# First full raw-Bass kernel for two residual-norm graph layers: fused layer-0 sweep over column panels, overlapped layer-norm hand-over, and three tiled Chebyshev sweeps

A Trainium2 kernel in raw Bass, reviewed for correctness before it was run.

## The reference

~~~python
import numpy as np
import jax
import jax.numpy as jnp
def _softmax(x, axis=-1):
    return jax.nn.softmax(x, axis=axis)
def _gelu(x):
    return jax.nn.gelu(x, approximate=True)
def _silu(x):
    return jax.nn.silu(x)
def _sigmoid(x):
    return jax.nn.sigmoid(x)
def _layernorm(x, axis=-1, eps=1e-05):
    m = jnp.mean(x, axis=axis, keepdims=True)
    v = jnp.var(x, axis=axis, keepdims=True)
    return (x - m) / jnp.sqrt(v + eps)
def _scatter_add(tgt, idx, src, axis=0):
    return tgt.at[idx].add(src)
def _segment_sum(src, seg, n):
    return jax.ops.segment_sum(src, seg, n)
kernel_name = 'mk_adj_resnorm_d2_adj_r2_eb8da8'
def setup_inputs(seed: int=0):
    np.random.seed(seed)
    _w = jnp.asarray
    def _rec_inputs():
        import jax
        import jax.numpy as jnp
        _gk = jax.random.key(seed)
        x = 0.0001732 + 1 * jax.random.normal(jax.random.fold_in(_gk, 1), (5120, 64), jnp.float32)
        _a = jax.random.bernoulli(jax.random.fold_in(_gk, 2), 0.0015625, (5120, 5120))
        _af = _a.astype(jnp.float32)
        _af = _af * jax.random.uniform(jax.random.fold_in(_gk, 3), (5120, 5120), jnp.float32, 0.05, 0.02)
        adj = _af
        return (x, adj)
    x, adj = _rec_inputs()
    def _L0_gnn_setup():
        import jax, jax.numpy as jnp
        import numpy as np
        N_USERS = 2048
        N_ITEMS = 3072
        EMB = 64
        LN_EPS = 1e-05
        key = jax.random.key(seed)
        ks = jax.random.split(key, 10)
        N = N_USERS + N_ITEMS
        ego = jax.random.normal(ks[0], (N, EMB), jnp.float32)
        adj = (jax.random.uniform(ks[1], (N, N), jnp.float32) < 0.01).astype(jnp.float32) * 0.02
        xav = float(np.sqrt(6.0 / (EMB + EMB)))
        W_u = jax.random.uniform(ks[2], (EMB, EMB), jnp.float32, -xav, xav)
        W_i = jax.random.uniform(ks[3], (EMB, EMB), jnp.float32, -xav, xav)
        diag_u = jax.random.uniform(ks[4], (N_USERS,), jnp.float32, 0.99, 1.01)
        diag_i = jax.random.uniform(ks[5], (N_ITEMS,), jnp.float32, 0.99, 1.01)
        par_u = jax.random.uniform(ks[6], (2,), jnp.float32, 0.0, 0.99)
        par_i = jax.random.uniform(ks[7], (2,), jnp.float32, 0.0, 0.99)
        ln_gamma = jnp.ones((EMB,), jnp.float32)
        ln_beta = jnp.zeros((EMB,), jnp.float32)
        return {'ego_embeddings': ego, 'adj': adj, 'W_u': W_u, 'diag_u': diag_u, 'par_u': par_u, 'W_i': W_i, 'diag_i': diag_i, 'par_i': par_i, 'ln_gamma': ln_gamma, 'ln_beta': ln_beta}
    _L0_gnn_all = _L0_gnn_setup()
    _L0_gnn_in = {k: v for k, v in _L0_gnn_all.items() if k in ('W_u', 'diag_u', 'par_u', 'W_i', 'diag_i', 'par_i', 'ln_gamma', 'ln_beta')}
    del _L0_gnn_all
    def _L1_gnn_setup():
        import jax, jax.numpy as jnp
        import numpy as np
        N, IN_F, OUT_F, K = (8192, 64, 64, 4)
        key = jax.random.key(seed)
        k1, k2, k3 = jax.random.split(key, 3)
        x = jax.random.normal(k1, (N, IN_F), dtype=jnp.float32)
        L_scaled = jax.random.normal(k2, (N, N), dtype=jnp.float32) / np.sqrt(N)
        fan_in, fan_out = (K * IN_F, OUT_F)
        bound = np.sqrt(6.0 / (fan_in + fan_out))
        weight = jax.random.uniform(k3, (K, IN_F, OUT_F), dtype=jnp.float32, minval=-bound, maxval=bound)
        bias = jnp.zeros((OUT_F,), dtype=jnp.float32)
        return {'x': x, 'L_scaled': L_scaled, 'weight': weight, 'bias': bias}
    _L1_gnn_all = _L1_gnn_setup()
    _L1_gnn_in = {k: v for k, v in _L1_gnn_all.items() if k in ('weight', 'bias')}
    del _L1_gnn_all
    return {'x': x, 'adj': adj, 'L0_gnn_W_u': _L0_gnn_in['W_u'], 'L0_gnn_diag_u': _L0_gnn_in['diag_u'], 'L0_gnn_par_u': _L0_gnn_in['par_u'], 'L0_gnn_W_i': _L0_gnn_in['W_i'], 'L0_gnn_diag_i': _L0_gnn_in['diag_i'], 'L0_gnn_par_i': _L0_gnn_in['par_i'], 'L0_gnn_ln_gamma': _L0_gnn_in['ln_gamma'], 'L0_gnn_ln_beta': _L0_gnn_in['ln_beta'], 'L1_gnn_weight': _L1_gnn_in['weight'], 'L1_gnn_bias': _L1_gnn_in['bias']}
def reference(x, adj, L0_gnn_W_u, L0_gnn_diag_u, L0_gnn_par_u, L0_gnn_W_i, L0_gnn_diag_i, L0_gnn_par_i, L0_gnn_ln_gamma, L0_gnn_ln_beta, L1_gnn_weight, L1_gnn_bias):
    import jax
    import jax.numpy as jnp
    def _L0_gnn_ref(ego_embeddings, adj, W_u, diag_u, par_u, W_i, diag_i, par_i, ln_gamma, ln_beta):
        import jax, jax.numpy as jnp
        import numpy as np
        N_USERS = 2048
        N_ITEMS = 3072
        EMB = 64
        LN_EPS = 1e-05
        nu = diag_u.shape[0]
        res = ego_embeddings
        ego_u = ego_embeddings[:nu]
        ego_i = ego_embeddings[nu:]
        u = par_u[0] * par_u[1] * (diag_u[:, None] * ego_u @ W_u) + ego_u
        i = par_i[0] * par_i[1] * (diag_i[:, None] * ego_i @ W_i) + ego_i
        e = jnp.concatenate([u, i], axis=0)
        h = adj @ (adj.T @ e)
        mu = jnp.mean(h, axis=-1, keepdims=True)
        var = jnp.var(h, axis=-1, keepdims=True)
        out = (h - mu) * jax.lax.rsqrt(var + LN_EPS) * ln_gamma + ln_beta + res
        return out
    def _L1_gnn_ref(x, L_scaled, weight, bias):
        import jax, jax.numpy as jnp
        import numpy as np
        N, IN_F, OUT_F, K = (8192, 64, 64, 4)
        Tx_prev2 = x
        Tx_prev1 = L_scaled @ x
        out = Tx_prev2 @ weight[0]
        if K > 1:
            out = out + Tx_prev1 @ weight[1]
        for k in range(2, K):
            Tx_curr = 2.0 * (L_scaled @ Tx_prev1) - Tx_prev2
            out = out + Tx_curr @ weight[k]
            Tx_prev2, Tx_prev1 = (Tx_prev1, Tx_curr)
        return out + bias
    x = _layernorm(x + _L0_gnn_ref(x, adj, L0_gnn_W_u, L0_gnn_diag_u, L0_gnn_par_u, L0_gnn_W_i, L0_gnn_diag_i, L0_gnn_par_i, L0_gnn_ln_gamma, L0_gnn_ln_beta), axis=-1)
    x = _layernorm(x + _L1_gnn_ref(x, adj, L1_gnn_weight, L1_gnn_bias), axis=-1)
    return x
_drawn_inputs = setup_inputs
def setup_inputs(seed=0):
    import zlib
    import numpy as np
    out = dict(_drawn_inputs(seed))
    spreads = {'L0_gnn_ln_gamma': (1.0, 0.2), 'L0_gnn_ln_beta': (0.0, 0.1), 'L1_gnn_bias': (0.0, 0.1)}
    factors = {'L0_gnn_diag_u': 8.0, 'L0_gnn_W_i': 6.213, 'L0_gnn_diag_i': 8.0}
    for name, (base, spread) in spreads.items():
        noise = np.random.default_rng([zlib.crc32(name.encode()), seed]).standard_normal(out[name].shape)
        drawn = base * np.exp(spread * noise) if base else spread * noise
        out[name] = jnp.asarray(drawn.astype(out[name].dtype))
    for name, factor in factors.items():
        out[name] = (out[name] * factor).astype(out[name].dtype)
    return out
~~~

## The kernel

A first version; none has passed the check yet.

The kernel computes both graph layers and their layer norms in one program on five engines with hand-placed semaphores. Layer 0 streams `adj` once in 256-column panels, forms `adj.T @ e` for one panel while transposing and multiplying the previous one, and keeps all of `h` in five PSUM banks. The last panel is drained segment by segment, so that the norms on the vector and scalar engines overlap the remaining tensor work and the first tiles of the next layer. Layer 1 runs three sweeps over 512x512 tiles transposed on the vector engine; it uses new rows as soon as they exist to shorten the later sweeps, and it forms the output from stored sums.

~~~python
from contextlib import ExitStack
import concourse.bass as bass
from concourse import mybir
F32 = mybir.dt.float32
BF16 = mybir.dt.bfloat16
ALU = mybir.AluOpType
ACT = mybir.ActivationFunctionType
AX = mybir.AxisListType.X
P = 128
H = 64
PH = 2 * H
Q32 = 32
BANK = 512
PW = 256
PB = PW // P
NQ = P // Q32
EPS = 1e-5
RAW = 4
TURNED = 2
DMA = 16
def resnorm_chebyshev(nc, x, adj, W_u, diag_u, par_u, W_i, diag_i, par_i, gamma, beta, weight, bias, out):
    N = adj.shape[0]
    NU = diag_u.shape[0]
    NB = N // P
    NG = N // BANK
    NJ = N // PW
    GB = BANK // P
    NS = NG // 2
    SB = 2 * GB
    UB = NU // P
    assert x.shape[1] == H and N % (2 * BANK) == 0 and NU % P == 0 and NG % 2 == 0 and NJ % 2 == 0
    assert (2 * NG) % RAW == 0 and (2 * NG) % TURNED == 0
    with ExitStack() as ctx:
        def sb(name, shape, dt=F32):
            return ctx.enter_context(nc.sbuf_tensor(name, shape, dt))
        def sem(name):
            return ctx.enter_context(nc.semaphore(name))
        panel_size = NB * PW
        shared = sb("shared", [P, 2 * panel_size + NB * H + 2 * PB * BANK])
        panels = [shared[:, k * panel_size:(k + 1) * panel_size].rearrange("p (b c) -> p b c", c=PW)
                  for k in range(2)]
        at = 2 * panel_size
        e = shared[:, at:at + NB * H].rearrange("p (b f) -> p b f", f=H)
        at += NB * H
        at_turned = [[shared[:, at + (2 * cc + gg) * BANK:at + (2 * cc + gg + 1) * BANK] for gg in range(2)]
                     for cc in range(PB)]
        sums1 = shared[:, 0:N]
        sums2 = shared[:, N:2 * N]
        p_turned = shared[0:H, 2 * N + NB * H:2 * N + NB * H + BANK]
        r_start = shared[:, 2 * N:2 * N + NB * H].rearrange("p (k f) -> p k f", f=H)
        terms = sb("terms", [P, NB, 3 * H])
        xq = sb("xq", [P, NB, H])
        raw = sb("raw", [P, RAW, GB * BANK])
        turned = sb("turned", [P, TURNED, GB * BANK])
        ident = sb("ident", [P, P])
        both = sb("both", [P, H])
        zeros = sb("zeros", [P, BANK], BF16)
        t_sum = sb("t_sum", [P, PW])
        t_cols = sb("t_cols", [P, 2, PB * H])
        scratch = sb("scratch", [P, 4, BANK])
        squares = sb("squares", [P, BANK])
        stats = sb("stats", [P, 8, 2 * GB])
        wu = sb("wu", [H, H])
        wi = sb("wi", [H, H])
        par = sb("par", [H, 4])
        scales = sb("scales", [H, 2])
        diag_rows = sb("diag_rows", [NB, P])
        diag = sb("diag", [P, NB])
        w = sb("w", [P, 4, H])
        w_sums1 = sb("w_sums1", [P, H])
        w_sums2 = sb("w_sums2", [P, H])
        w_sums3 = sb("w_sums3", [P, H])
        w_p = sb("w_p", [H, H])
        rows = sb("rows", [P, 3, H])
        banks = [ctx.enter_context(nc.psum_tensor(f"bank{i}", [P, BANK], F32)) for i in range(8)]
        h_bank = banks[0:NS]
        t_bank = banks[5]
        turn_bank = banks[6:8]
        sum_bank = banks[6:8]
        back_bank = banks[5]
        pt_bank = banks[4]
        out_bank = banks[2:4]
        consts_loaded = sem("consts_loaded")
        x_loaded = sem("x_loaded")
        xq_loaded = sem("xq_loaded")
        xq_made = sem("xq_made")
        late_loaded = sem("late_loaded")
        zeroed = sem("zeroed")
        ident_made = sem("ident_made")
        diag_turned = sem("diag_turned")
        x_scaled = sem("x_scaled")
        x_turned = sem("x_turned")
        x_copied = sem("x_copied")
        e_product = sem("e_product")
        e_made = sem("e_made")
        seg_loaded = [[sem(f"seg_loaded{k}_{s}") for s in range(NS)] for k in range(2)]
        seg_done = sem("seg_done")
        at_made = [sem(f"at_made{gg}") for gg in range(2)]
        at_copied = [sem(f"at_copied{gg}") for gg in range(2)]
        at_used = [sem(f"at_used{gg}") for gg in range(2)]
        t_summed = sem("t_summed")
        t_copied = sem("t_copied")
        t_combined = sem("t_combined")
        t_ready = sem("t_ready")
        h_copied = sem("h_copied")
        h_turned = sem("h_turned")
        y_copied = sem("y_copied")
        normed = sem("normed")
        dve_step = sem("dve_step")
        pool_step = sem("pool_step")
        var_made = sem("var_made")
        root_made = sem("root_made")
        raw_loaded = [sem(f"raw_loaded{k}") for k in range(RAW)]
        tile_turned = sem("tile_turned")
        tile_used = sem("tile_used")
        row_copied = sem("row_copied")
        row_kept = sem("row_kept")
        row_back = sem("row_back")
        row_written = sem("row_written")
        weights_made = sem("weights_made")
        pt_turned = sem("pt_turned")
        pt_copied = sem("pt_copied")
        out_summed = sem("out_summed")
        out_taken = sem("out_taken")
        out_made = sem("out_made")
        out_stored = [sem(f"out_stored{k}") for k in range(2)]
        SEGS = [NS - 1 - k for k in range(NS)]
        DOWN = [NG - 1 - k for k in range(NG)]
        sweep2 = [(g, c) for g in DOWN for c in [*range(NG - 1, g + 1, -1), g, *([g + 1] if g + 1 < NG else [])]]
        sweep3 = [(g, c) for g in DOWN for c in range(g, -1, -1)]
        T2 = NG * NG
        late_tiles = sweep2 + sweep3
        row_end = {n: (n + 1) * NG for n in range(NG)}
        for n in range(NG, 3 * NG):
            row_end[n] = row_end[n - 1] + (n - NG + 1 if n < 2 * NG else 3 * NG - n)
        PAIR = 2 * NG
        ROWS1, ROWS2 = NG, 2 * NG
        def by_chunk(a, width):
            return a.rearrange("p (k f) -> p k f", f=width)
        def wide(a, count):
            return a.rearrange("p (k o) -> p k o", o=1).to_broadcast([P, count, H])
        def quarter(a, g, q):
            return a[BANK * g + P * q:BANK * g + P * (q + 1), :].rearrange("(c j) f -> j c f", j=Q32)
        def chunk_order(a):
            return a.rearrange("p (q c j) -> p c q j", q=NQ, j=Q32)
        def split(a):
            return a.rearrange("p (c q j) -> p c q j", q=NQ, j=Q32)
        block = ctx.enter_context(nc.Block())
        @block.sync
        def _(sp):
            sp.dma_start(diag_rows[0:UB, :], diag_u.rearrange("(b p) -> b p", p=P)).then_inc(consts_loaded, DMA)
            sp.dma_start(diag_rows[UB:NB, :], diag_i.rearrange("(b p) -> b p", p=P)).then_inc(consts_loaded, DMA)
            sp.dma_start(e[:, :, :], x.rearrange("(b p) f -> p b f", p=P)).then_inc(x_loaded, DMA)
            sp.dma_start(wu[:, :], W_u).then_inc(consts_loaded, DMA)
            sp.dma_start(wi[:, :], W_i).then_inc(consts_loaded, DMA)
            for k, a in enumerate((par_u, par_i)):
                sp.dma_start(par[:, 2 * k:2 * k + 2], a.rearrange("(o n) -> o n", o=1).to_broadcast([H, 2]))\
                    .then_inc(consts_loaded, DMA)
            seg_rows = adj.rearrange("(s b p) c -> s p b c", p=P, b=SB)
            with sp.Fori(0, NJ // 2) as two:
                for slot in range(2):
                    for k, s in enumerate(SEGS):
                        sp.wait_ge(seg_done, two * (2 * NS) + (slot * NS + k + 1))
                        sp.dma_start(panels[slot][:, s * SB:(s + 1) * SB, :],
                                     seg_rows[s][:, :, bass.ds(two * (2 * PW) + slot * PW, PW)])\
                            .then_inc(seg_loaded[slot][s], DMA)
            block_rows = adj.rearrange("(b i) c -> i b c", i=Q32)
            def load_tile(slot, t, first_block, column):
                sp.wait_ge(tile_turned, t + 1)
                for q in range(NQ):
                    sp.dma_start(raw[Q32 * q:Q32 * (q + 1), slot, :].rearrange("p (b c) -> p b c", c=P),
                                 block_rows[:, bass.ds(first_block, BANK // Q32), column + P * q:column + P * (q + 1)])\
                        .then_inc(raw_loaded[slot], DMA)
            with sp.Fori(0, NG // 2) as two:
                for n in range(PAIR):
                    load_tile(n % RAW, two * PAIR + n, (two * 2 + n // NG) * (BANK // Q32), DOWN[n % NG] * BANK)
            for n, (g, c) in enumerate(late_tiles):
                load_tile((T2 + n) % RAW, T2 + n, g * (BANK // Q32), c * BANK)
        @block.gpsimd
        def _(pool):
            nc.gpsimd.memset(ident[:, :], 0.0).then_inc(pool_step, 1)
            nc.gpsimd.memset(both[:, :], 0.0).then_inc(pool_step, 1)
            pool.wait_ge(pool_step, 2)
            nc.gpsimd.affine_select(out=ident[:, :], in_=ident[:, :], compare_op=ALU.not_equal, fill=1.0,
                                    base=0, pattern=[[-1, P]], channel_multiplier=1).then_inc(ident_made, 1)
            nc.gpsimd.affine_select(out=both[:, :], in_=both[:, :], compare_op=ALU.not_equal, fill=1.0,
                                    base=0, pattern=[[-1, H]], channel_multiplier=1).then_inc(pool_step, 1)
            pool.wait_ge(pool_step, 3)
            nc.gpsimd.affine_select(out=both[:, :], in_=both[:, :], compare_op=ALU.not_equal, fill=1.0,
                                    base=-H, pattern=[[-1, H]], channel_multiplier=1).then_inc(ident_made, 1)
            for k, a in enumerate((gamma, beta, bias)):
                pool.dma_start(rows[:, k, :], a.rearrange("(o f) -> o f", o=1).to_broadcast([P, H]))\
                    .then_inc(late_loaded, DMA)
            for k in range(2):
                pool.dma_start(w[H * k:H * (k + 1), :, :], weight.rearrange("k i o -> i k o"))\
                    .then_inc(late_loaded, DMA)
            for g in range(NG):
                for q in range(NQ):
                    pool.dma_start(xq[Q32 * q:Q32 * (q + 1), g * GB:(g + 1) * GB, :], quarter(x, g, q))\
                        .then_inc(xq_loaded, DMA)
            nc.gpsimd.memset(zeros[:, :], 0.0).then_inc(zeroed, 1)
            nc.gpsimd.memset(terms[:, :, H:3 * H], 0.0).then_inc(zeroed, 1)
            pool.wait_ge(late_loaded, DMA * 5)
            pool.wait_ge(xq_loaded, DMA * NG * NQ)
            nc.gpsimd.tensor_tensor(out=xq[:, :, :], in0=xq[:, :, :], in1=xq[:, :, :], op=ALU.add)\
                .then_inc(pool_step, 1)
            pool.wait_ge(pool_step, 4)
            nc.gpsimd.tensor_tensor(out=xq[:, :, :], in0=xq[:, :, :],
                                    in1=rows[:, 1:2, :].to_broadcast([P, NB, H]), op=ALU.add).then_inc(xq_made, 1)
            for n, g in enumerate(DOWN):
                pool.wait_ge(out_made, n + 1)
                for q in range(NQ):
                    pool.dma_start(quarter(out, g, q), by_chunk(scratch[Q32 * q:Q32 * (q + 1), 2 + n % 2, 0:GB * H], H))\
                        .then_inc(out_stored[n % 2], DMA)
            for k in range(2):
                pool.wait_ge(out_stored[k], DMA * NQ * (NG // 2))
        @block.vector
        def _(dve):
            steps = [0]
            def chain(instruction):
                steps[0] += 1
                instruction.then_inc(dve_step, 1)
                dve.wait_ge(dve_step, steps[0])
            roots = [0]
            def center(y, sq, count):
                s1, s2, inv = (stats[:, i, 0:count] for i in range(3))
                roots[0] += 1
                chain(nc.vector.tensor_reduce(out=s1, in_=y, axis=AX, op=ALU.add))
                chain(nc.vector.tensor_scalar(s1, s1, 1.0 / H, None, ALU.mult))
                chain(nc.vector.tensor_tensor(y, y, wide(s1, count), ALU.subtract))
                chain(nc.vector.tensor_tensor(sq, y, y, ALU.mult))
                chain(nc.vector.tensor_reduce(out=s2, in_=sq, axis=AX, op=ALU.add))
                nc.vector.tensor_scalar(s2, s2, 1.0 / H, EPS, ALU.mult, ALU.add).then_inc(var_made, 1)
                dve.wait_ge(root_made, roots[0])
                chain(nc.vector.reciprocal(inv, stats[:, 3, 0:count]))
                return wide(inv, count)
            dve.sem_inc(tile_turned, RAW)
            dve.wait_ge(consts_loaded, DMA * 6)
            chain(nc.vector.tensor_tensor(scales[:, 0:1], par[:, 0:1], par[:, 1:2], ALU.mult))
            chain(nc.vector.tensor_tensor(scales[:, 1:2], par[:, 2:3], par[:, 3:4], ALU.mult))
            chain(nc.vector.tensor_scalar(wu[:, :], wu[:, :], scales[:, 0:1], None, ALU.mult))
            chain(nc.vector.tensor_scalar(wi[:, :], wi[:, :], scales[:, 1:2], None, ALU.mult))
            dve.wait_ge(diag_turned, 1)
            chain(nc.vector.tensor_copy(diag[:, :], t_bank[:, 0:NB]))
            dve.wait_ge(x_loaded, DMA)
            for g in DOWN:
                b = slice(g * GB, (g + 1) * GB)
                nc.vector.tensor_tensor(terms[:, b, 0:H], e[:, b, :], wide(diag[:, b], GB), ALU.mult)\
                    .then_inc(x_scaled, 1)
            for n, g in enumerate(DOWN):
                b = slice(g * GB, (g + 1) * GB)
                dve.wait_ge(e_product, n + 1)
                nc.vector.tensor_tensor(e[:, b, :], by_chunk(banks[n % 2][:, 0:GB * H], H), e[:, b, :], ALU.add)\
                    .then_inc(e_made, 1)
            dve.sem_inc(at_copied[1], 1)
            with dve.Fori(0, NJ - 1) as j:
                for k in range(NS):
                    for cc in range(PB):
                        n = j * (NS * PB) + (k * PB + cc)
                        dve.wait_ge(at_made[1], n + 1)
                        dve.wait_ge(at_used[1], n + 1)
                        nc.vector.tensor_copy(at_turned[cc][1], turn_bank[1][:, :]).then_inc(at_copied[1], 1)
            dve.wait_ge(late_loaded, DMA * 5)
            lo, hi = slice(0, H), slice(H, P)
            nc.vector.tensor_tensor(w_p[:, :], w[lo, 0, :], w[lo, 2, :], ALU.subtract).then_inc(weights_made, 1)
            nc.vector.tensor_tensor(w_sums1[lo, :], w[lo, 1, :], w[lo, 3, :], ALU.subtract).then_inc(weights_made, 1)
            nc.vector.tensor_scalar(w_sums1[hi, :], w[hi, 2, :], 2.0, None, ALU.mult).then_inc(weights_made, 1)
            nc.vector.tensor_scalar(w_sums2[lo, :], w[lo, 2, :], 2.0, None, ALU.mult).then_inc(weights_made, 1)
            nc.vector.tensor_scalar(w_sums2[hi, :], w[hi, 3, :], 2.0, None, ALU.mult).then_inc(weights_made, 1)
            nc.vector.tensor_scalar(w_sums3[:, :], w[:, 3, :], 2.0, None, ALU.mult).then_inc(weights_made, 1)
            def turn_tile(t, slot, place, loads):
                dve.wait_ge(raw_loaded[slot], loads)
                dve.wait_ge(tile_used, t + 1)
                nc.vector.transpose(turned[:, place, :].rearrange("p (c b i) -> p b c i", c=GB, i=Q32),
                                    raw[:, slot, :].rearrange("p (b c i) -> p b c i", c=GB, i=Q32))\
                    .then_inc(tile_turned, 1)
            turn_tile(0, 0, 0, DMA * NQ)
            turn_tile(1, 1, 1, DMA * NQ)
            dve.wait_ge(xq_made, 1)
            for n, s in enumerate(SEGS):
                y, sq = by_chunk(scratch[:, 2 + n % 2, :], H), by_chunk(squares[:, :], H)
                k = slice(2 * s * GB, 2 * (s + 1) * GB)
                dve.wait_ge(y_copied, n + 1)
                chain(nc.vector.tensor_tensor(y, y, center(y, sq, 2 * GB), ALU.mult))
                chain(nc.vector.tensor_tensor(y, y, rows[:, 0:1, :].to_broadcast([P, 2 * GB, H]), ALU.mult))
                chain(nc.vector.tensor_tensor(y, y, xq[:, k, :], ALU.add))
                nc.vector.tensor_tensor(terms[:, k, 0:H], y, center(y, sq, 2 * GB), ALU.mult).then_inc(normed, 1)
                for t in range(2 * n + 2, min(2 * n + 4, NG)):
                    turn_tile(t, t % RAW, t % TURNED, DMA * NQ * (t // RAW + 1))
            def write_q(n, chunks):
                dve.wait_ge(row_back, n + 1)
                got = by_chunk(back_bank[:, :], PH)
                nc.vector.tensor_copy(terms[:, chunks, H:2 * H], got[:, :, 0:H])
                nc.vector.scalar_tensor_tensor(out=r_start[:, chunks, :], in0=got[:, :, H:PH], scalar=2.0,
                                               in1=terms[:, chunks, 0:H], op0=ALU.mult, op1=ALU.subtract)\
                    .then_inc(row_written, 1)
            def write_r(n, g):
                dve.wait_ge(row_back, n + 1)
                k = slice(g * GB, (g + 1) * GB)
                nc.vector.scalar_tensor_tensor(out=terms[:, k, 2 * H:3 * H], in0=by_chunk(back_bank[:, 0:GB * H], H),
                                               scalar=2.0, in1=r_start[:, k, :], op0=ALU.mult, op1=ALU.add)\
                    .then_inc(row_written, 1)
            def sweep1_tiles(two, i_from, i_to):
                for i in range(i_from, i_to):
                    turn_tile(two * PAIR + i, i % RAW, i % TURNED,
                              two * (DMA * NQ * PAIR // RAW) + DMA * NQ * (i // RAW + 1))
            sweep1_tiles(0, NG, NG + 2)
            write_q(0, slice(0, GB))
            sweep1_tiles(0, NG + 2, PAIR)
            with dve.Fori(1, NG // 2) as two:
                for r in range(2):
                    row = two * 2 + (r - 1)
                    sweep1_tiles(two, r * NG, r * NG + 2)
                    write_q(row, bass.ds(row * GB, GB))
                    sweep1_tiles(two, r * NG + 2, (r + 1) * NG)
            def late_tile(n):
                turn_tile(T2 + n, (T2 + n) % RAW, (T2 + n) % TURNED, DMA * NQ * ((T2 + n) // RAW + 1))
            def finish(n, g):
                y, sq = by_chunk(scratch[:, 2 + n % 2, 0:GB * H], H), by_chunk(squares[:, 0:GB * H], H)
                k = slice(g * GB, (g + 1) * GB)
                if n >= 2:
                    dve.wait_ge(out_stored[n % 2], DMA * NQ * (n // 2))
                dve.wait_ge(out_summed, n + 1)
                nc.vector.tensor_tensor(y, by_chunk(out_bank[n % 2][:, 0:GB * H], H), terms[:, k, 0:H], ALU.add)\
                    .then_inc(out_taken, 1)
                dve.wait_ge(out_taken, n + 1)
                chain(nc.vector.tensor_tensor(y, y, rows[:, 2:3, :].to_broadcast([P, GB, H]), ALU.add))
                nc.vector.tensor_tensor(y, y, center(y, sq, GB), ALU.mult).then_inc(out_made, 1)
            n = 0
            for i, g in enumerate(DOWN):
                for k in range(NG - g):
                    late_tile(n)
                    n += 1
                    if i == 0:
                        write_q(NG - 1, slice((NG - 1) * GB, NG * GB))
                    elif k == 1:
                        write_r(ROWS1 + i - 1, DOWN[i - 1])
            for i, g in enumerate(DOWN):
                for k in range(g + 1):
                    late_tile(n)
                    n += 1
                    if i == 0 and k == 1:
                        write_r(ROWS2 - 1, DOWN[-1])
                    if i > 0 and k == min(1, g):
                        finish(i - 1, DOWN[i - 1])
            finish(NG - 1, DOWN[-1])
        @block.scalar
        def _(act):
            for n in range(NG):
                act.wait_ge(x_turned, n + 1)
                if n >= 2:
                    act.wait_ge(e_product, n - 1)
                nc.scalar.copy(scratch[0:H, n % 2, :], turn_bank[n % 2][0:H, :]).then_inc(x_copied, 1)
            act.sem_inc(at_copied[0], 1)
            def copy_turned(gg, cc, n):
                act.wait_ge(at_made[gg], n + 1)
                act.wait_ge(at_used[gg], n + 1)
                nc.scalar.copy(at_turned[cc][gg], turn_bank[gg][:, :]).then_inc(at_copied[gg], 1)
            def keep_t(slot, j):
                act.wait_ge(t_summed, j + 1)
                nc.scalar.copy(t_sum[:, :], t_bank[:, 0:PW]).then_inc(t_copied, 1)
                act.wait_ge(t_combined, j + 1)
                nc.scalar.copy(t_cols[:, slot, :], t_bank[:, PW:PW + PB * H]).then_inc(t_ready, 1)
            def layer0_panel(slot, j):
                for u in range(NS * PB):
                    copy_turned(0, u % PB, (j - 1) * (NS * PB) + u)
                keep_t(slot, j)
            keep_t(0, 0)
            with act.Fori(0, NJ // 2 - 1) as two:
                layer0_panel(1, two * 2 + 1)
                layer0_panel(0, two * 2 + 2)
            layer0_panel(1, NJ - 1)
            def take_h(n, s):
                for gg in range(2):
                    act.wait_ge(at_used[gg], PB + (NJ - 1) * (NS * PB) + (n + 1) * PB)
                nc.scalar.copy(split(scratch[:, n % 2, :]), chunk_order(h_bank[s][:, :])).then_inc(h_copied, 1)
            def take_y(n, s):
                act.wait_ge(h_turned, n + 1)
                if n >= 2:
                    act.wait_ge(normed, n - 1)
                nc.scalar.copy(scratch[:, 2 + n % 2, :].rearrange("p (g c f) -> p c g f", g=2, f=H),
                               h_bank[s][:, :].rearrange("p (c g f) -> p c g f", g=2, f=H)).then_inc(y_copied, 1)
            def root(n, count):
                act.wait_ge(var_made, n + 1)
                nc.scalar.activation(stats[:, 3, 0:count], stats[:, 1, 0:count], ACT.Sqrt).then_inc(root_made, 1)
            for k, s in enumerate(SEGS):
                for cc in range(PB):
                    for gg in range(2):
                        copy_turned(gg, cc, (NJ - 1) * (NS * PB) + k * PB + cc)
                    if k >= 1:
                        (take_h, take_y)[cc](k - 1, SEGS[k - 1])
                if k >= 2:
                    root(2 * k - 4, 2 * GB)
                    root(2 * k - 3, 2 * GB)
            take_h(NS - 1, SEGS[-1])
            take_y(NS - 1, SEGS[-1])
            for n in range(2 * NS - 4, 2 * NS):
                root(n, 2 * GB)
            def take_row(n, parity, tiles, kept):
                act.wait_ge(tile_used, TURNED + tiles)
                nc.scalar.copy(split(scratch[:, parity, :]), chunk_order(sum_bank[parity][:, :])).then_inc(row_copied, 1)
                if kept is not None:
                    act.wait_ge(row_copied, n + 1)
                    nc.scalar.copy(kept, scratch[:, parity, :]).then_inc(row_kept, 1)
            take_row(0, 0, NG, sums1[:, 0:BANK])
            take_row(1, 1, 2 * NG, sums1[:, BANK:2 * BANK])
            with act.Fori(1, NG // 2) as two:
                for r in range(2):
                    take_row(two * 2 + r, r, (two * 2 + r + 1) * NG, sums1[:, bass.ds((two * 2 + r) * BANK, BANK)])
            for i, g in enumerate(DOWN):
                take_row(ROWS1 + i, i % 2, row_end[ROWS1 + i], sums2[:, g * BANK:(g + 1) * BANK])
            for i, g in enumerate(DOWN):
                if i >= 1:
                    root(2 * NS + i - 1, GB)
                take_row(ROWS2 + i, i % 2, row_end[ROWS2 + i], None)
                act.wait_ge(pt_turned, i + 1)
                if i >= 1:
                    act.wait_ge(out_summed, i)
                nc.scalar.copy(p_turned, pt_bank[0:H, :]).then_inc(pt_copied, 1)
            root(2 * NS + NG - 1, GB)
        @block.tensor
        def _(pe):
            pe.sem_inc(seg_done, 2 * NS)
            pe.sem_inc(at_used[0], PB)
            pe.sem_inc(at_used[1], PB)
            pe.sem_inc(tile_used, TURNED)
            pe.wait_ge(ident_made, 2)
            pe.wait_ge(consts_loaded, DMA * 6)
            nc.tensor.transpose(t_bank[:, 0:NB], diag_rows[:, :], ident[0:NB, 0:NB]).then_inc(diag_turned, 1)
            def turn_x(n, g):
                pe.wait_ge(x_scaled, n + 1)
                if n >= 2:
                    pe.wait_ge(x_copied, n - 1)
                for c in range(GB):
                    last = nc.tensor.transpose(turn_bank[n % 2][0:H, c * P:(c + 1) * P],
                                               terms[:, g * GB + c, 0:H], ident[:, :])
                last.then_inc(x_turned, 1)
            def multiply_x(n, g):
                pe.wait_ge(x_copied, n + 1)
                if n >= 2:
                    pe.wait_ge(e_made, n - 1)
                for c in range(GB):
                    W = wu if g * GB + c < UB else wi
                    last = nc.tensor.matmul(banks[n % 2][:, c * H:(c + 1) * H], scratch[0:H, n % 2, c * P:(c + 1) * P],
                                            W[:, :], start=True, stop=True)
                last.then_inc(e_product, 1)
            turn_x(0, DOWN[0])
            for n, g in enumerate(DOWN):
                if n + 1 < NG:
                    turn_x(n + 1, DOWN[n + 1])
                multiply_x(n, g)
            pe.wait_ge(e_made, NG)
            def add_t(slot, k, half, half_count, signal=None):
                s = SEGS[k]
                last = None
                for b in range(half * SB // half_count, (half + 1) * SB // half_count):
                    odd = b % 2
                    if last and signal:
                        last.then_inc(signal, 1)
                        signal = None
                    last = nc.tensor.matmul(t_bank[H * odd:H * (odd + 1), 0:PW], e[:, s * SB + b, :],
                                            panels[slot][:, s * SB + b, :], start=(k == 0 and b < 2),
                                            stop=(k == NS - 1 and b >= SB - 2))
                return last
            def turn_blocks(slot, k, cc, n):
                s = SEGS[k]
                for gg in range(2):
                    pe.wait_ge(at_copied[gg], n + 1)
                    for b in range(GB):
                        last = nc.tensor.transpose(turn_bank[gg][:, b * P:(b + 1) * P],
                                                   panels[slot][:, s * SB + gg * GB + b, cc * P:(cc + 1) * P],
                                                   ident[:, :])
                    last.then_inc(at_made[gg], 1)
            def add_h(slot, k, cc, n, stop):
                for gg in range(2):
                    pe.wait_ge(at_copied[gg], n + 2)
                    last = nc.tensor.matmul(h_bank[SEGS[k]][H * gg:H * (gg + 1), :], t_cols[:, slot, cc * H:(cc + 1) * H],
                                            at_turned[cc][gg], start=False, stop=stop, skip_group_check=True)
                    last.then_inc(at_used[gg], 1)
            def combine_t(j):
                pe.wait_ge(t_copied, j + 1)
                for cc in range(PB):
                    last = nc.tensor.matmul(t_bank[:, PW + cc * H:PW + (cc + 1) * H], t_sum[:, cc * P:(cc + 1) * P],
                                            both[:, :], start=True, stop=True)
                last.then_inc(t_combined, 1)
            def layer0_panel(slot, j, loads):
                units = [(k, cc) for k in range(NS) for cc in range(PB)]
                for u, (k, cc) in enumerate(units):
                    n = (j - 1) * len(units) + u
                    turn_blocks(1 - slot, k, cc, n)
                    if u == 0:
                        pe.wait_ge(t_ready, j)
                    if cc == 0:
                        pe.wait_ge(seg_loaded[slot][SEGS[k]], loads)
                    last = add_t(slot, k, cc, PB, seg_done if cc == PB - 1 else None)
                    if u == len(units) - 1:
                        last.then_inc(t_summed, 1)
                    if u > 0:
                        add_h(1 - slot, *units[u - 1], n - 1, False)
                add_h(1 - slot, *units[-1], n, False)
                combine_t(j)
            for k in range(NS):
                pe.wait_ge(seg_loaded[0][SEGS[k]], DMA)
                last = add_t(0, k, 0, 1)
            last.then_inc(t_summed, 1)
            pe.wait_ge(zeroed, 1)
            for s in SEGS:
                nc.tensor.matmul(h_bank[s][:, :], zeros[:, 0:P], zeros[:, :], start=True, stop=False,
                                 skip_group_check=True)
            combine_t(0)
            with pe.Fori(0, NJ // 2 - 1) as two:
                layer0_panel(1, two * 2 + 1, (two + 1) * DMA)
                layer0_panel(0, two * 2 + 2, (two + 2) * DMA)
            layer0_panel(1, NJ - 1, (NJ // 2) * DMA)
            def turn_h(n, s):
                pe.wait_ge(h_copied, n + 1)
                for c in range(GB):
                    last = nc.tensor.transpose(h_bank[s][:, c * P:(c + 1) * P], scratch[:, n % 2, c * P:(c + 1) * P],
                                               ident[:, :])
                last.then_inc(h_turned, 1)
            pe.wait_ge(t_ready, NJ)
            units = [(k, cc) for k in range(NS) for cc in range(PB)]
            for u, (k, cc) in enumerate([*units, (NS, 0), (NS, 1)]):
                n = (NJ - 1) * len(units) + u
                if k < NS:
                    turn_blocks(1, k, cc, n)
                if cc == 1 and k >= 1:
                    turn_h(k - 1, SEGS[k - 1])
                if 0 < u <= len(units):
                    add_h(1, *units[u - 1], n - 1, cc == 0)
            def add_tile(t, place, c, parity, first, last_tile, columns, middle=None):
                pe.wait_ge(tile_turned, t + 1 + RAW)
                for i in range(GB):
                    if i == GB // 2 and middle:
                        middle()
                    last = nc.tensor.matmul(sum_bank[parity][:, :], terms[:, c * GB + i, columns],
                                            turned[:, place, i * BANK:(i + 1) * BANK],
                                            start=(first and i == 0), stop=(last_tile and i == GB - 1))
                last.then_inc(tile_used, 1)
            def add_tile_halves(t, place, c, parity, first, last_tile, middle=None):
                pe.wait_ge(tile_turned, t + 1 + RAW)
                for i in range(GB):
                    if i == GB // 2 and middle:
                        middle()
                    odd = i % 2
                    last = nc.tensor.matmul(sum_bank[parity][H * odd:H * (odd + 1), :],
                                            terms[:, c * GB + i, 2 * H:3 * H],
                                            turned[:, place, i * BANK:(i + 1) * BANK],
                                            start=(first and i < 2), stop=(last_tile and i >= GB - 2))
                last.then_inc(tile_used, 1)
            def turn_row(n, parity, width):
                pe.wait_ge(row_copied, n + 1)
                for c in range(GB):
                    last = nc.tensor.transpose(back_bank[:, c * width:(c + 1) * width],
                                               scratch[0:width, parity, c * P:(c + 1) * P], ident[0:width, 0:width])
                last.then_inc(row_back, 1)
            def sweep1_row(row, parity, tile, first_row=False):
                for k, c in enumerate(DOWN):
                    if first_row and k % 2 == 0:
                        pe.wait_ge(normed, k // 2 + 1)
                    if k == 1 and not first_row:
                        pe.wait_ge(row_written, row)
                    middle = (lambda: turn_row(row - 1, 1 - parity, PH)) if k == 0 and not first_row else None
                    add_tile(tile + k, (parity * NG + k) % TURNED, c, parity, k == 0, k == NG - 1,
                             slice(0, PH), middle)
            pe.wait_ge(zeroed, 2)
            sweep1_row(0, 0, 0, first_row=True)
            sweep1_row(1, 1, NG)
            with pe.Fori(1, NG // 2) as two:
                for r in range(2):
                    sweep1_row(two * 2 + r, r, two * PAIR + r * NG)
            t = T2
            for i, g in enumerate(DOWN):
                mine = [c for row, c in sweep2 if row == g]
                before = ROWS1 + i - 1
                if i == 0:
                    turn_row(before, 1, PH)
                for k, c in enumerate(mine):
                    if k == len(mine) - 1:
                        pe.wait_ge(row_written, before + 1)
                    middle = (lambda: turn_row(before, 1 - i % 2, H)) if k == 0 and i > 0 else None
                    add_tile(t, t % TURNED, c, i % 2, k == 0, k == len(mine) - 1, slice(H, 3 * H), middle)
                    t += 1
            def turn_p(i, g):
                for c in range(GB):
                    last = nc.tensor.transpose(pt_bank[0:H, c * P:(c + 1) * P], terms[:, g * GB + c, 0:H], ident[:, :])
                last.then_inc(pt_turned, 1)
            def output(i, g):
                pe.wait_ge(row_copied, ROWS2 + i + 1)
                pe.wait_ge(row_kept, ROWS2)
                pe.wait_ge(weights_made, 6)
                pe.wait_ge(pt_copied, i + 1)
                if i >= 2:
                    pe.wait_ge(out_taken, i - 1)
                for c in range(GB):
                    o = out_bank[i % 2][:, c * H:(c + 1) * H]
                    at = slice(g * BANK + c * P, g * BANK + (c + 1) * P)
                    here = slice(c * P, (c + 1) * P)
                    nc.tensor.matmul(o, sums1[:, at], w_sums1[:, :], start=True, stop=False)
                    nc.tensor.matmul(o, sums2[:, at], w_sums2[:, :], start=False, stop=False)
                    nc.tensor.matmul(o, scratch[:, i % 2, here], w_sums3[:, :], start=False, stop=False)
                    last = nc.tensor.matmul(o, p_turned[:, here], w_p[:, :], start=False, stop=True)
                last.then_inc(out_summed, 1)
            for i, g in enumerate(DOWN):
                for k in range(g + 1):
                    c = g - k
                    middle = None
                    if k == 0 and i == 0:
                        middle = lambda: turn_row(ROWS2 - 1, 1, H)
                    elif k == 0:
                        middle = lambda: turn_p(i - 1, DOWN[i - 1])
                    if i == 0 and k == g:
                        pe.wait_ge(row_written, ROWS2)
                    add_tile_halves(t, t % TURNED, c, i % 2, k == 0, k == g, middle)
                    t += 1
                    if k == 0 and i > 0:
                        output(i - 1, DOWN[i - 1])
            turn_p(NG - 1, DOWN[-1])
            output(NG - 1, DOWN[-1])
_INS = ["x", "adj", "L0_gnn_W_u", "L0_gnn_diag_u", "L0_gnn_par_u", "L0_gnn_W_i", "L0_gnn_diag_i", "L0_gnn_par_i",
        "L0_gnn_ln_gamma", "L0_gnn_ln_beta", "L1_gnn_weight", "L1_gnn_bias"]
def kernel(**inputs):
    import numpy as _np
    import concourse.bacc as _bacc
    from concourse.bass_utils import run_bass_kernel_spmd as _run
    nc = _bacc.Bacc("TRN2", target_bir_lowering=False, num_devices=1)
    arrays, args = {}, []
    for name in _INS:
        a = _np.ascontiguousarray(inputs[name])
        arrays[f"in_{name}"] = a
        args.append(nc.dram_tensor(f"in_{name}", a.shape, mybir.dt.from_np(a.dtype), kind="ExternalInput").ap())
    shape = inputs["x"].shape
    args.append(nc.dram_tensor("out_0", shape, F32, kind="ExternalOutput").ap())
    resnorm_chebyshev(nc, *args)
    r = _run(nc, [arrays], core_ids=[0])
    return r.results[0]["out_0"]
~~~

## The check

The check is the build for the chip, then a run in the instruction-level simulator with its race detector on. The run must end, and the outputs must be finite and agree with the reference within bounds. The ways it can end:

A. it passes
B. a data race: two accesses to the same memory (SBUF, PSUM or DRAM) that nothing orders, a PSUM bank conflict among them
C. a semaphore race: a wait that different increments can meet, or an increment or clear that is not ordered with a wait and can change what the wait sees
D. deadlock or hang: instructions wait on each other for ever, whether the build finds the cycle, the simulator stops, or the run times out
E. NaN or inf turns up in an output or on the way
F. wrong values: finite, but they differ from the reference by more than the check allows
G. a read of memory that was never written or still holds another tile's data, or an access out of bounds
H. the build refuses the kernel: no space, an operand or instruction that the hardware rules do not allow, or a check of the builder such as low-precision accumulation
I. the chip stops the program with an error

## The review, before the run

**Space and build.** N=5120 gives NB=40, NG=10, NJ=20, NS=5. SBUF sums to about 208,800 bytes per partition. The Trainium skill's page "SBUF — State Buffer" leaves about 208 KiB (212,992 bytes), so it fits narrowly. About 60 semaphores are used. All eight banks are assigned, and reuse is by phase. Matmul outputs start at partition 0 or 64 and are at most 512 wide.

**Start phase, safe.** `consts_loaded` gets six DMAs and is waited at `DMA * 6`. Banks 0/1 are guarded by `e_made` and banks 6/7 by `x_copied`. The diag copy out of bank 5 precedes `pe.wait_ge(e_made, NG)`. The Pool memset of `terms[:, :, H:3 * H]` and the DVE writes to columns 0:H are disjoint.

**Panels, safe.** `seg_done` starts at 10. Panel j-1, segment k raises it to 10+5(j-1)+k+1, which is exactly what the load of panel j+1 waits for. The signal rides on a matmul issued after both transposes of that segment.

**Transposed blocks, safe.** Copy n waits for `at_used` n+1 (seed 2), so use n-2 is over. `turn_blocks` waits for copy n-1 and `add_h` for copy n. DVE does the gg=1 copies 0..189 and ACT takes over at 190, ordered through PE.

**t_bank, safe.** `t_copied`, `t_combined` and `t_ready` keep ACT reads and PE writes of bank 5 apart. The h banks are seeded by a zero matmul with start, so start=False accumulates correctly.

**Layout, safe.** The 32x32 block transposes give partition 32q+i, chunk c ↔ column 128q+32c+i. This matches `quarter`, `xq` and the `split`/`chunk_order` copies.

**Hand-over from layer 0 to sweep 1: least trust.** Three engines run fixed programs here.

- DVE: `turn_tile(0)` and `turn_tile(1)` fill both places of `turned`. Segment n=0 then calls `center` twice (`var_made` 1 and 2) and raises `normed`. Still inside n=0, `for t in range(2 * n + 2, min(2 * n + 4, NG))` calls `turn_tile(2)`, which does `dve.wait_ge(tile_used, t + 1)`, that is 3.
- `tile_used` is seeded with `TURNED` = 2 and otherwise rises only in `add_tile` and `add_tile_halves`. The first such call is in `sweep1_row(0, 0, 0, first_row=True)`, after PE's whole last-panel loop and its final `turn_h(4)`.
- ACT: `if k >= 2: root(2 * k - 4, ...)` sits inside the segment loop. At k=2 it does roots 0 and 1, which segment 0 supplies. At k=3 it does `root(2)`, which waits for `var_made` 3. That increment comes from DVE's segment 1, behind `turn_tile(2)`.
- PE: at u=9 (k=4, cc=1, n=199) `turn_blocks` waits for `at_copied[0]` >= 200. The seed plus copies 0..197 give 199. Copy 198 belongs to ACT's k=4 pass, behind `root(2)`.

So DVE holds at `tile_used` 2 of 3, ACT at `var_made` 2 of 3, and PE at `at_copied[0]` 199 of 200. Each waits for the next: DVE needs PE's first sweep tile, PE needs ACT's copy, ACT needs DVE's second segment. No other engine increments these semaphores, and no timing avoids the cycle, because each order is program order.

`take_y(2)` does not break in first: it needs `normed` 1, which DVE raises before `turn_tile(2)`. Breaking the cycle needs either ACT to finish the k=4 copies and both remaining `take_h` calls before root 2, or DVE to postpone tiles 2 and 3.

**Later code, never reached.** Raw slots are released by `tile_turned` with seed 4. `row_back`, `row_written` and `out_stored` counts look consistent (`out_stored` ends at 320 each). Numerics are fp32 with eps 1e-5 in both norms.

**Races before that point.** Dependent DVE steps go through `chain`, and the `stats` exchange is fenced by `var_made` and `root_made`. `scratch[:, n % 2]` in `take_h(n+2)` is ordered after `turn_h(n)` by the `at_used` wait. Nothing open was found.

Chances: A 2%, B 4%, C 2%, D 85%, E 1%, F 1%, G 1%, H 3%, I 1%.

Forecast: D.

## The result

The version deadlocked.

~~~text
DeadlockException: Deadlock detected!
simulate(): machine quiescent with 43 timeline(s) still parked — deadlock:
  core 0 I-1243: parked on SemWait { wait: SyncWait { sync_type: semaphore, id: 157, ant_name: Some("out_made"), wait_mode: sem_ge_imm, wait_value: Some(1), wait_reg: None }, receive_overhead_ns: 8 }
  core 0 I-1452: parked on SemWait { wait: SyncWait { sync_type: semaphore, id: 147, ant_name: Some("tile_used"), wait_mode: sem_ge_imm, wait_value: Some(3), wait_reg: None }, receive_overhead_ns: 7 }
  core 0 I-1454: parked on DeviceAcquire { device: Engine { engine: DVE, component: WAIT_STAGE }, role: OTHER, parts: DeviceParts { mask: 65535, mode: 0 } }
  core 0 I-2654: parked on SemWait { wait: SyncWait { sync_type: semaphore, id: 140, ant_name: Some("var_made"), wait_mode: sem_ge_imm, wait_value: Some(3), wait_reg: None }, receive_overhead_ns: 8 }
  core 0 I-2656: parked on DeviceAcquire { device: Engine { engine: Activation, component: WAIT_STAGE }, role: OTHER, parts: DeviceParts { mask: 65535, mode: 0 } }
  core 0 I-2658: parked on DeviceAcquire { device: Engine { engine: Activation, component: WAIT_STAGE }, role: OTHER, parts: DeviceParts { mask: 65535, mode: 0 } }
  core 0 I-3808: parked on DeviceAcquire { device: Engine { engine: PE, component: WAIT_STAGE }, role: OTHER, parts: DeviceParts { mask: 65535, mode: 0 } }
  core 0 I-3808: parked on SemWait { wait: SyncWait { sync_type: semaphore, id: 126, ant_name: Some("at_copied0"), wait_mode: sem_ge_imm, wait_value: Some(200), wait_reg: None }, receive_overhead_ns: 29 }
  core 0 I-3809: parked on DeviceAcquire { device: Engine { engine: PE, component: WAIT_STAGE }, role: OTHER, parts: DeviceParts { mask: 65535, mode: 0 } }
  core 0 I-3810: parked on DeviceAcquire { device: Engine { engine: PE, component: WAIT_STAGE }, role: OTHER, parts: DeviceParts { mask: 65535, mode: 0 } }
  core 0 I-3811: parked on DeviceAcquire { device: Engine { engine: PE, component: WAIT_STAGE }, role: OTHER, parts: DeviceParts { mask: 65535, mode: 0 } }
  core 0 I-3813: parked on DeviceAcquire { device: Engine { engine: PE, component: WAIT_STAGE }, role: OTHER, parts: DeviceParts { mask: 65535, mode: 0 } }
  core 0 I-3814: parked on DeviceAcquire { device: Engine { engine: PE, component: WAIT_STAGE }, role: OTHER, parts: DeviceParts { mask: 65535, mode: 0 } }
  core 0 I-3815: parked on DeviceAcquire { device: Engine { engine: PE, component: WAIT_STAGE }, role: OTHER, parts: DeviceParts { mask: 65535, mode: 0 } }
[cut]
~~~

## The repair

A later version passed the same check. Against the failing version:

~~~diff
--- before.py
+++ after.py
@@ -157,17 +157,18 @@
                 sp.dma_start(par[:, 2 * k:2 * k + 2], a.rearrange("(o n) -> o n", o=1).to_broadcast([H, 2]))\
                     .then_inc(consts_loaded, DMA)
             seg_rows = adj.rearrange("(s b p) c -> s p b c", p=P, b=SB)
-            with sp.Fori(0, NJ // 2) as two:
+            with sp.Fori(1, NJ // 2 + 1) as pair:
+                end = sp.snap(pair * (2 * PW))
                 for slot in range(2):
                     for k, s in enumerate(SEGS):
-                        sp.wait_ge(seg_done, two * (2 * NS) + (slot * NS + k + 1))
+                        sp.wait_ge(seg_done, pair * (2 * NS) + ((slot - 2) * NS + k + 1))
                         sp.dma_start(panels[slot][:, s * SB:(s + 1) * SB, :],
-                                     seg_rows[s][:, :, bass.ds(two * (2 * PW) + slot * PW, PW)])\
+                                     seg_rows[s][:, :, bass.ds(end + (slot - 2) * PW, PW)])\
                             .then_inc(seg_loaded[slot][s], DMA)
             block_rows = adj.rearrange("(b i) c -> i b c", i=Q32)
             def load_tile(slot, t, first_block, column):
                 sp.wait_ge(tile_turned, t + 1)
-                for q in range(NQ):
+                for q in reversed(range(NQ)):
                     sp.dma_start(raw[Q32 * q:Q32 * (q + 1), slot, :].rearrange("p (b c) -> p b c", c=P),
                                  block_rows[:, bass.ds(first_block, BANK // Q32), column + P * q:column + P * (q + 1)])\
                         .then_inc(raw_loaded[slot], DMA)
@@ -285,7 +286,7 @@
                 chain(nc.vector.tensor_tensor(y, y, rows[:, 0:1, :].to_broadcast([P, 2 * GB, H]), ALU.mult))
                 chain(nc.vector.tensor_tensor(y, y, xq[:, k, :], ALU.add))
                 nc.vector.tensor_tensor(terms[:, k, 0:H], y, center(y, sq, 2 * GB), ALU.mult).then_inc(normed, 1)
-                for t in range(2 * n + 2, min(2 * n + 4, NG)):
+                for t in {NS - 3: (2, 3), NS - 2: (4, 5), NS - 1: range(6, NG)}.get(n, ()):
                     turn_tile(t, t % RAW, t % TURNED, DMA * NQ * (t // RAW + 1))
             def write_q(n, chunks):
                 dve.wait_ge(row_back, n + 1)
~~~

## Which parts matter

Each of these was run through the same check:

- only the part of the repair at lines 160 to 165 (from `with sp.Fori(0, NJ // 2) as two:`) of the failing version: deadlocked, as before
- only the part of the repair at lines 170 to 170 (from `for q in range(NQ):`) of the failing version: deadlocked, as before
- only the part of the repair at lines 288 to 288 (from `for t in range(2 * n + 2, min(2 * n + 4, NG)):`) of the failing version: passed the check

## Why

The fault is the place of tiles 2 and 3 in the DVE program. The line is `for t in range(2 * n + 2, min(2 * n + 4, NG)):` inside the segment loop. For n=0 it turns tiles 2 and 3 at the end of the first norm segment.

`turn_tile(2)` does `dve.wait_ge(tile_used, t + 1)`, which is 3. `tile_used` is seeded by `pe.sem_inc(tile_used, TURNED)` with 2. Otherwise it rises only when PE finishes a sweep tile, first in `sweep1_row(0, 0, 0, first_row=True)`. In PE's code that call stands after the whole last-panel loop, including `turn_h(4)`.

The three programs, in code order, with NS=5, PB=2 and NJ=20:

- **DVE.** Tiles 0 and 1 are turned against the seed of 2. Segment 0 calls `center` twice, so `var_made` reaches 2, and then raises `normed` to 1. `turn_tile(2)` comes next, and only after it come segment 1 and the third `var_made`.
- **ACT.** In the last-panel loop, k=2 ends with roots 0 and 1, which segment 0 supplies. The pass k=3 makes copies 196 and 197, does `take_h(2)` and `take_y(2)`, and then calls `root(2)`, which waits for `var_made` 3. Copy 198 stands after it, in pass k=4.
- **PE.** At u=9 (k=4, cc=1) n is 190+9=199, and `turn_blocks` waits for `at_copied[0]` to reach 200. The seed of 1 plus copies 0 to 197 gives 199. The first sweep tile stands after this wait.

DVE therefore waits for PE's first sweep tile, PE for ACT's copy 198, and ACT for DVE's segment 1. Each increment stands in its engine's program behind that engine's own wait, so no timing breaks the cycle. The message shows the three values: `tile_used` 3, `var_made` 3 and `at_copied0` 200. The wait on `out_made` 1 is the Pool engine waiting for the first output, a consequence of the stall. The other entries printed are parked on `WAIT_STAGE`.

The repaired line turns tiles 2 and 3 after segment NS-3=2, tiles 4 and 5 after segment 3, and tiles 6 to 9 after segment 4. Segments 0 to 2 supply `var_made` 1 to 6, which is exactly roots 0 to 5, all the roots ACT takes inside its last-panel loop. ACT can then finish copies 198 and 199 and reach `take_h(4)`. PE can finish `turn_h(4)` and use tile 0, and `tile_used` reaches 3. The later waits also close by reading: tiles 4 and 5 need tiles 2 and 3 used, which need `normed` 2, and tiles 6 to 9 need tiles 4 to 7 used, which need at most `normed` 4.

This part alone passed the check. No wait was removed or loosened, so it cures the cycle and does not merely silence the report.

The other two parts, each alone, deadlocked as before. In the `sp.Fori` rewrite, `pair` is `two + 1`, and the wait values and column offsets come out the same as before. `reversed(range(NQ))` only changes the order in which four DMAs are issued. Neither touches the cycle.

The shift has a lower limit by the code. If tiles 2 and 3 moved only to the end of segment 1, ACT would pass roots 2 and 3 but stop at `root(4)`, before `take_h(4)`. PE would then stop at `turn_h(4)`, and DVE still at `tile_used` 3 (not run).

The tool text is cut, so the rest of the 43 parked entries are not shown. What the two unrelated parts gain is not settled either.

## On a chip

It would also hang on a chip, because the cycle lies in the program order of three engines and no other instruction increments the semaphores concerned. This rests on the code and on the Trainium skill's page "Debugging Trainium Hangs", which lists an unsatisfiable set of semaphore waits as a cause of hangs; no chip run is shown.

## The review in hindsight

The review was right, and the three values it gave (`tile_used` 2 of 3, `var_made` 2 of 3, `at_copied[0]` 199 of 200) match the three waits in the message. The deciding step was to write out the DVE, ACT and PE programs over the hand-over side by side with real counts. It noted that `tile_used` "otherwise rises only in `add_tile` and `add_tile_halves`", and placed the first such call after PE's whole last-panel loop. It also checked that `take_y(2)` could not stop ACT earlier.

One flaw lies in its remedy. It said the cycle could be broken by "DVE to postpone tiles 2 and 3", without saying how far. A postponement by one segment leaves ACT at `root(4)` before `take_h(4)`, and PE at `turn_h(4)`. The lines `if k >= 2:` and `root(2 * k - 4, 2 * GB)` show that, with ACT's program as it stands, segments 0 to 2 must supply all six `var_made` before the first DVE wait for `tile_used` beyond its seed.

## What to carry to other kernels

When work of a next phase is slipped into the loop of the current one, compare the seed of its buffer semaphore with the first wait beyond that seed. Here two slots were free, and the third tile needed a consumer that stood behind the whole current phase. Then list, for each engine, what stands after its blocked wait and who needs it. The run of the single changed line shows that moving such a wait later in one engine's program can be the whole repair, with no semaphore changed.
